# A change to a kernel

A Trainium2 kernel in raw Bass. Each change is traced through the code before it is run; then its result is given, and at the end why.

## The inputs

The reference program's inputs, by name, type and shape:

~~~text
x: float32 [8, 128, 128]
ctx_768: float32 [8, 77, 96]
L0_xattn_q_w: float32 [128, 128]
L0_xattn_q_b: float32 [128]
L0_xattn_kv_w: float32 [96, 256]
L0_xattn_kv_b: float32 [256]
L0_xattn_proj_w: float32 [128, 128]
L0_xattn_proj_b: float32 [128]
L0_ffn_norm_scale: float32 [128]
L0_ffn_wg: float32 [128, 16]
L0_ffn_bg: float32 [16]
L0_ffn_w1: float32 [16, 128, 256]
L0_ffn_b1: float32 [16, 256]
L0_ffn_w2: float32 [16, 128, 128]
L0_ffn_b2: float32 [16, 128]
L1_xattn_Wq: float32 [128, 1024]
L1_xattn_Wk: float32 [96, 1024]
L1_xattn_Wv: float32 [96, 1024]
L1_xattn_Wo: float32 [1024, 128]
L1_xattn_bo: float32 [128]
L1_ffn_Wr: float32 [128, 8]
L1_ffn_br: float32 [8]
L1_ffn_W1: float32 [8, 128, 512]
L1_ffn_b1: float32 [8, 512]
L1_ffn_W2: float32 [8, 512, 128]
L1_ffn_b2: float32 [8, 128]
~~~

## The kernel

This version passes the check below. Parts that the changes do not touch are left out, as marked.

~~~python
from contextlib import ExitStack
import numpy as np
import concourse.bass as bass
from concourse import mybir
ALU = mybir.AluOpType
ACT = mybir.ActivationFunctionType
F32 = mybir.dt.float32
I32 = mybir.dt.int32
U32 = mybir.dt.uint32
AX_X = mybir.AxisListType.X
B = 8
T = 128
D = 128
M = 77
DC = 96
NH = 16
HD = (8, 64)
VW = 32
NG = 4
GH = NH // NG
GM = GH * M
E = (16, 8)
TOPK = (4, 1)
REGION = 8
UNIT = (2, 1)
# ... lines 26 to 44 left out
C_HEAD = C_IOTA + 48
C_RB = C_HEAD + 4
# ... lines 47 to 53 stand in the diff
    c[:, C_ID:C_ID + 128] = np.eye(128)
    c[:, C_LT:C_LT + 128] = p[:, None] < p[None, :]
# ... lines 56 to 72 stand in the diff
        ("xnT", 6, 0): "S0", ("logits", 6, 0): "S1", ("rank", 6, 0): "S2",
        ("xnT", 7, 0): "S3", ("logits", 7, 0): "S0", ("rank", 7, 0): "S1"}
def bank_of(what, layer, b, n=0):
    if layer and (what, b, n) in LAST:
        return LAST[what, b, n]
    return BANK[layer]["pv"][n] if what == "pv" else BANK[layer][what]
def plan_banks():
    job, count = {}, {}
    def use(bank, *what):
        count[bank] = count.get(bank, 0) + 1
        job[(bank, *what)] = count[bank]
# ... lines 84 to 91 left out
    def scores(layer, b):
        for g in range(NG):
            use(f"S{g}", "scores", layer, b, g)
    def product(what, layer, b, n=0):
        use(bank_of(what, layer, b, n), what, layer, b, n)
    def transposed(layer, b, g):
        use(f"T{g % 2}", "pT", layer, b, g)
# ... lines 99 to 127 stand in the diff
            transposed(1, b, 0)
# ... lines 129 to 184 left out
        for bank, share in LOOP_SHARE.items():
# ... lines 186 to 203 left out
    base(1)
# ... lines 205 to 211 stand in the diff
    xs_dram = nc.dram_tensor("dispatched", [rows, D], F32, kind="Internal").ap()
    ys_dram = [nc.dram_tensor(f"expert_out{n}", [UNITS[n] * UNIT[n] * 128, D], F32, kind="Internal").ap() for n in range(2)]
    with ExitStack() as ctx:
        def sb(name, shape, dt=F32):
# ... lines 216 to 226 stand in the diff
        X = sb("X", [128, B, D])
# ... lines 228 to 267 left out
        scratch = sb("scratch", [128, 2 * NG * GM])
# ... lines 269 to 274 stand in the diff
        OT = sb("OT", [128, 8, 128])
        XNT = sb("XNT", [128, 128])
        zeros = sb("zeros", [128, 128])
# ... lines 278 to 281 left out
        rstd = sb("rstd", [128, B])
# ... lines 283 to 289 stand in the diff
        vsum = sb("vsum", [128, B])
        vrec = sb("vrec", [128, B])
        gates = sb("gates", [128, B, 4])
# ... lines 293 to 301 stand in the diff
        mexp = sb("mexp", [128, 64])
# ... lines 303 to 307 left out
        region_shift = sb("region_shift", [128, 16])
        red = sb("red", [128, B, 4])
        yslot = sb("yslot", [128, B, 4], U32)
        gfT = sb("gfT", [16, B * 128])
        G = sb("G", [128, 2, 4, 128])
# ... lines 313 to 320 left out
        ld_b = sem("ld_b")
# ... lines 322 to 329 left out
        zeroed = [sem(f"zeroed{n}") for n in range(REGION + 1)]
        xb_ready = sem("xb_ready")
        ln_stats = sem("ln_stats")
# ... lines 333 to 338 stand in the diff
        vdif_ready = sem("vdif_ready")
        vexp_ready = sem("vexp_ready")
        mask_ready = sem("mask_ready")
        slot_ready = sem("slot_ready")
        scattered = [sem(f"scattered{n}") for n in range(2)]
        gf_ready = sem("gf_ready")
# ... lines 345 to 347 left out
        yslot_ready = sem("yslot_ready")
# ... lines 349 to 361 left out
        def J(b, *what):
            return job[(b, *what)]
# ... lines 364 to 371 stand in the diff
            return f"S{q % 4}"
# ... lines 373 to 377 left out
        def unit_count(layer, i, d, q, ring=1):
# ... lines 379 to 457 left out
        def _(pool):
            steps = [0]
            def link(ins):
                steps[0] += 1
                ins.then_inc(pool_step, 1)
                pool.wait_ge(pool_step, steps[0])
# ... lines 464 to 505 left out
            for b in range(B + 2):
# ... lines 507 to 514 stand in the diff
                    scatter(0, b - 2)
# ... lines 516 to 553 left out
            pool.wait_ge(freed["O"], J("O", "table", 1))
            pool.wait_ge(scattered[1], 16 * B * TOPK[1])
            expert_loop(pool, expert_steps(1), 1, 0)
            pool.wait_ge(yslot_ready, 2)
# ... lines 558 to 563 left out
        def _(act):
            act.dma_start(C[:], cst).then_inc(ld_a, 16)
# ... lines 566 to 571 stand in the diff
            act.wait_ge(ld_a, LD_A)
            act.wait_ge(ones_v, 1)
            for n in range(2):
                bk = ("O", "M")[n]
                copy_out(bk, J(bk, "v0", n), V0[:, 4 * n:4 * n + 4, :, 0:8],
# ... lines 577 to 593 stand in the diff
                if b > 0:
                    act.wait_ge(filled["M"], J("M", "q", b - 1, 1))
                copy_out("M", J("M", "xT", b), XT1[:], bank["M"][:, 0:128])
            def q_out(b, n):
                if b >= 2:
                    act.wait_ge(filled["S3"], J("S3", "scores", 1, b - 2, 3))
# ... lines 600 to 607 stand in the diff
                    pk, done = product("proj", layer, b - 1) if b else product("proj", 0, B - 1)
# ... lines 609 to 615 left out
            def xnT_out(layer, b):
                bk, use = product("xnT", layer, b)
                if b > 0 or layer:
# ... lines 619 to 629 stand in the diff
                for n in range(start, start + count):
                    bk = f"S{n % 4}"
                    c, half = n // 2, n % 2
                    act.wait_ge(filled[bk], J(bk, "k1", n))
                    for k in range(2):
                        r = slice(64 * k, 64 * k + 64)
                        ins = nc.scalar.activation(K1[r, c, k, 308 * half:308 * half + 308], bank[bk][r, 0:308],
# ... lines 637 to 680 stand in the diff
                    xT_out(b + 1)
                    pT_out(1, b, 1)
# ... lines 683 to 686 left out
# ... lines 687 to 700 stand in the diff
                oT_out(1, B - 2, 1)
                pT_out(1, B - 1, 2)
                pT_out(1, B - 1, 3)
# ... lines 704 to 714 stand in the diff
                    copy_out(bk, J(bk, "gT", layer, n), gfT[0:E[layer], 512 * n:512 * n + 512],
                             bank[bk][0:E[layer], :])
            attention_0()
            k1_out(8, 2)
# ... lines 719 to 724 stand in the diff
                def step(i, p, first, last):
                    if not last:
# ... lines 727 to 730 left out
                        tb = tbank(p)
                        act.wait_ge(filled[tb], unit_use(tb, layer, i, 0, p))
# ... lines 733 to 777 left out
            for b in range(B):
                act.wait_ge(combined, B + b + 1)
                act.dma_start(out[b], X[:, b, :]).then_inc(out_done, 16)
        @block.vector
        def _(dve):
            steps = [0]
            def link(ins):
                steps[0] += 1
                ins.then_inc(dve_step, 1)
                dve.wait_ge(dve_step, steps[0])
            def stats(src, b):
# ... lines 789 to 794 stand in the diff
# ... lines 795 to 805 left out
            for b in range(B):
                nc.vector.tensor_scalar(XA[:, b, :], X[:, b, :], mv[:, b, 0:1], rstd[:, b:b + 1],
                                        ALU.subtract, ALU.mult).then_inc(xa_ready, 1)
# ... lines 809 to 823 stand in the diff
                    .then_inc(freed[bk], 1)
# ... lines 825 to 850 left out
            def normed(layer, b):
                dve.wait_ge(rt_rstd, layer * B + b + 1)
                if layer == 0:
                    link(nc.vector.tensor_scalar(XF[:, b, :], XR[:, b, :], mv[:, b, 0:1], rstd[:, b:b + 1],
                                                 ALU.subtract, ALU.mult))
                    nc.vector.scalar_tensor_tensor(XN[:, b, :], XF[:, b, :], rrms[:, b:b + 1], ns_sb[:],
                                                   ALU.mult, ALU.mult).then_inc(xn_ready, 1)
                else:
                    nc.vector.tensor_scalar(XN[:, b, :], XR[:, b, :], mv[:, b, 0:1], rstd[:, b:b + 1],
                                            ALU.subtract, ALU.mult).then_inc(xn_ready, 1)
            def choose(layer, b):
# ... lines 862 to 864 left out
# ... lines 865 to 899 stand in the diff
                rows = G[:, b % 2, :, :] if layer == 0 else G[:, b // 4, b % 4:b % 4 + 1, :]
# ... lines 901 to 914 left out
            def attn_norm(b):
                dve.wait_ge(ln_rstd, 1 + b + 1)
# ... lines 917 to 964 stand in the diff
# ... lines 965 to 984 left out
            def tables(layer):
# ... lines 986 to 990 left out
# ... lines 991 to 1003 stand in the diff
                dve.wait_ge(freed["O"], J("O", "count", layer))
                nc.vector.tensor_scalar(act_bc[0:nc_, :], C[0:nc_, C_ONE:C_ONE + 128], act_c[0:nc_, :], None, ALU.mult)\
                    .then_inc(act_ready, 1)
                dve.wait_ge(filled["O"], J("O", "pos", layer))
                nc.vector.tensor_copy(pos_c[0:nc_, :], bank["O"][0:nc_, 0:1]).then_inc(freed["O"], 1)
                dve.wait_ge(freed["O"], J("O", "pos", layer))
                nc.vector.tensor_scalar(ohj[0:nc_, 0:nt], C[0:nc_, C_IOTA:C_IOTA + nt], pos_c[0:nc_, :],
                                        act_c[0:nc_, :], ALU.is_equal, ALU.mult).then_inc(ohj_ready, 1)
                dve.wait_ge(filled["O"], J("O", "table", layer))
                nc.vector.tensor_scalar(table[0:1, 0:nt], bank["O"][0:1, 0:nt], float(REGION * e), None, ALU.add)
                ins = nc.vector.tensor_copy(table[0:1, nt:2 * nt], bank["O"][0:1, nt:2 * nt])
# ... lines 1015 to 1040 stand in the diff
                    dve.wait_ge(filled[bk], J(bk, "b2", layer, n))
# ... lines 1042 to 1044 left out
                dve.wait_ge(freed["T1"], J("T1", "b2", layer, 1))
# ... lines 1046 to 1048 left out
            def expert_steps(layer):
                def step(i, p, first, last):
# ... lines 1051 to 1061 left out
                    if scaled:
                        d, q = scaled
                        number = unit_count(0, i, d, q)
# ... lines 1065 to 1100 left out
        def _(pe):
            def use(bk, n):
                if n > 1:
                    pe.wait_ge(freed[bk], n - 1)
                return bank[bk]
# ... lines 1106 to 1140 left out
            def scores(layer, b, groups=range(NG)):
                if layer == 0 and b % 4 == 0 and groups[0] == 0:
                    pe.wait_ge(freed[f"T{b // 4}"], J(f"T{b // 4}", "q0", b // 4))
                    pe.wait_ge(freed[f"T{b // 4}"], J(f"T{b // 4}", "k0", b // 4))
                if layer == 1:
                    pe.wait_ge(freed["M"], J("M", "q", b, groups[-1] // 2))
                    if b == 0:
                        pe.wait_ge(keys1_zeroed, 2)
                        pe.wait_ge(keys1_half, 1)
                        for n in range(4):
                            pe.wait_ge(freed[f"S{n}"], J(f"S{n}", "k1", 12 + n))
                for g in groups:
                    o = use(f"S{g}", J(f"S{g}", "scores", layer, b, g))
                    if layer == 0:
                        r = slice(32 * g, 32 * g + 32)
                        ins = nc.tensor.matmul(o[:, 0:GM], QT0[r, T * b:T * b + T],
                                               KX0[r, :, M * b:M * b + M], start=True, stop=True)
                    else:
                        for c in (2 * g, 2 * g + 1):
                            ins = nc.tensor.matmul(o[:, 2 * M * (c % 2):2 * M * (c % 2 + 1)], QT1[:, b % 2, c, :],
                                                   K1[:, c, :, M * b:M * b + M], start=True, stop=True)
                    ins.then_inc(filled[f"S{g}"], 1)
# ... lines 1163 to 1174 stand in the diff
                    for m in range(2):
                        pe.wait_ge(freed[("O", "M")[m]], J(("O", "M")[m], "v0", m))
                if layer == 1 and b == 0 and g == 0:
                    pe.wait_ge(ones_v, 2)
                    for m in range(4):
                        pe.wait_ge(freed[f"S{m}"], J(f"S{m}", "v1", 12 + m))
                tb = f"T{g % 2}"
                pe.wait_ge(freed[tb], J(tb, "pT", layer, b, g))
                d = HD[1] + 1
                for j in range(GH):
                    h = GH * g + j
                    pt = PT[:, g, 128 * j:128 * j + 128]
                    if layer:
                        ins = nc.tensor.matmul(bank[bk][:, d * j:d * j + d], pt, V1[:, b, h, :], start=True, stop=True)
# ... lines 1189 to 1199 stand in the diff
            def outT(layer, b, n):
                bk, number = product("oT", layer, b, n)
# ... lines 1202 to 1212 left out
            def proj(layer, b):
                bk, number = product("proj", layer, b)
                o = use(bk, number)
                for n in range(1 + layer):
# ... lines 1217 to 1224 stand in the diff
                        ins = nc.tensor.matmul(o[:, 0:128], OT[:, c, :], Wo_sb[:, c, :], start=(c == 0), stop=(c == 7))
                ins.then_inc(filled[bk], 1)
            def xnT(layer, b):
                bk, number = product("xnT", layer, b)
                o = use(bk, number)
                pe.wait_ge(xn_ready, layer * B + b + 1)
                nc.tensor.transpose(o[:, 0:128], XN[:, b, :], ident).then_inc(filled[bk], 1)
            def logits(layer, b):
                bk, number = product("logits", layer, b)
# ... lines 1234 to 1238 left out
            def rank(layer, b):
                bk, number = product("rank", layer, b)
# ... lines 1241 to 1249 stand in the diff
                pe.wait_ge(xa_ready, B + b + 1)
                nc.tensor.transpose(o[:, 0:128], XA[:, b, :], ident).then_inc(filled["M"], 1)
# ... lines 1252 to 1268 left out
            def attention_0():
# ... lines 1270 to 1279 stand in the diff
                        k1(5, 1)
                    if routed:
                        xnT(0, b - 2)
# ... lines 1283 to 1315 stand in the diff
                    last, routed = 0 <= b - 1, 0 <= b - 2
# ... lines 1317 to 1365 left out
            def tables(layer):
# ... lines 1367 to 1378 left out
                nc.tensor.matmul(ps[0:n, 0:1], C[0:n, C_LT:C_LT + n], act_c[0:n, :], start=True, stop=True)\
                    .then_inc(filled["O"], 1)
# ... lines 1381 to 1384 left out
                nc.tensor.matmul(ps[0:1, 0:nt], C[0:n, o + 1:o + 2], ohj[0:n, 0:nt], start=True, stop=True)
                nc.tensor.matmul(ps[0:1, nt:2 * nt], C[0:n, o + 2:o + 3], ohj[0:n, 0:nt], start=True, stop=True)\
                    .then_inc(filled["O"], 1)
                ps = use("M", J("M", "start", layer))
                nc.tensor.matmul(ps[:, 0:e], act_bc[0:n, :], C[0:n, o + 3:o + 3 + e], start=True, stop=True)\
                    .then_inc(filled["M"], 1)
            def base(layer):
                e = E[layer]
                for m in range(2):
                    ps = use(f"T{m}", J(f"T{m}", "gT", layer, m))
                    pe.wait_ge(gf_ready, layer + 1)
# ... lines 1396 to 1398 left out
                for m in range(2):
# ... lines 1400 to 1403 left out
                                               b2_l[layer][:], start=True, stop=True)
# ... lines 1405 to 1410 stand in the diff
            def expert_steps(layer):
                unit = UNIT[layer]
                def step(i, p, first, last):
                    if not last:
                        tb = tbank(p)
                        pe.wait_ge(freed[tb], unit_use(tb, layer, i, 0, p) - 1)
# ... lines 1417 to 1424 left out
                    if where:
                        d, q = where
                        tb, hbk = tbank(q), hbank(q)
# ... lines 1428 to 1470 left out
            tables(1)
# ... lines 1472 to 1478 stand in the diff
           L1_xattn_Wq, L1_xattn_Wk, L1_xattn_Wv, L1_xattn_Wo, L1_xattn_bo,
# ... lines 1480 to 1488 left out
    arrays = {
# ... lines 1490 to 1495 stand in the diff
        "kv_b": a(L0_xattn_kv_b).reshape(2, 128).T,
# ... lines 1497 to 1518 left out
    build(nc, out=out, **aps)
    r = run_bass_kernel_spmd(nc, [{f"{k}_dram": v for k, v in arrays.items()}], core_ids=[0])
    return r.results[0]["out_dram"]
~~~

## The check

Each version is built for the chip and then run in the instruction-level simulator with its race detector on. The run must end, and the outputs must be finite and agree with the reference within bounds. A version can fail by a data race, a semaphore race, a deadlock, NaN or inf, wrong values, a read of memory that it has not written, or a refusal by the build. The simulator fills memory that was never written with NaN and refuses most reads of bytes that still belong to an earlier tile.

## Change 1, to the kernel above

~~~diff
--- before.py
+++ after.py
@@ -47,7 +47,8 @@
 C_PL = C_RB + 16
 C_PL_W = 3 + 16
 C_NH = C_PL + 2 * C_PL_W
-C_ALL = C_NH + 1
+C_RS = C_NH + 1
+C_ALL = C_RS + 32
 def shape_constants():
     c = np.zeros((128, C_ALL), np.float32)
     p = np.arange(128)
@@ -56,17 +57,24 @@
     c[:, C_ONE:C_ONE + 128] = 1
     c[:, C_IOTA:C_IOTA + 48] = np.arange(48)
     c[:, C_HEAD:C_HEAD + 4] = (p[:, None] % 32) // 8 == np.arange(4)[None, :]
-    c[:, C_RB:C_RB + 16] = np.arange(16) * REGION * 128
+    c[0, C_RB:C_RB + 16] = np.arange(16) * REGION * 128
     for layer in range(2):
         o = C_PL + layer * C_PL_W
         e, t = p // CAND[layer], p % CAND[layer]
-        c[:, o] = 128 * UNIT[layer] * t
+        c[:, o] = 128 * UNIT[layer] * t + REGION * 128 * e
+        c[:, C_RS + 16 * layer:C_RS + 16 * layer + E[layer]] = REGION * 128 * np.arange(E[layer])
         c[:, o + 1] = REGION * e + UNIT[layer] * t - REGION * E[layer]
         c[:, o + 2] = e
         c[:, o + 3:o + 3 + E[layer]] = 128 * UNIT[layer] * (e[:, None] < np.arange(E[layer])[None, :])
     c[:, C_NH] = -0.5
     return c
-BANK = ({"xnT": "M", "pv": "OOOO", "u": "O", "oT": "M", "logits": "M", "proj": "M", "rank": "M"},
+def head_rows():
+    c = np.zeros((128, GH, M), np.float32)
+    for p in range(128):
+        if p % 32 < GH:
+            c[p, p % 32] = 1
+    return c
+BANK = ({"xnT": "T0", "u": "O", "oT": "T1", "logits": "M", "proj": "M", "rank": "M"},
         {"xT": "M", "q": "M", "xnT": "O", "pv": "OMMO", "oT": "O", "logits": "O", "proj": "M", "rank": "O"})
 LAST = {("oT", 6, 1): "M", ("pv", 7, 0): "S0", ("pv", 7, 1): "S1", ("pv", 7, 2): "S2", ("pv", 7, 3): "S3",
         ("xnT", 5, 0): "T0", ("logits", 5, 0): "T1", ("rank", 5, 0): "T1", ("oT", 7, 0): "O", ("oT", 7, 1): "T0",
@@ -99,29 +107,27 @@
     def attention_0():
         for b in range(B + 2):
             now, last, routed = b < B, 0 <= b - 1 < B, 0 <= b - 2 < B
+            if now:
+                transposed(0, b, 0)
+                transposed(0, b, 1)
             if last:
                 product("u", 0, b - 1)
-            if now:
-                transposed(0, b, 0)
             if routed:
                 product("xnT", 0, b - 2)
-            if now:
-                transposed(0, b, 1)
-                product("pv", 0, b)
+            if b + 1 < B:
+                scores(0, b + 1)
             if last:
                 product("oT", 0, b - 1)
             if now:
                 transposed(0, b, 2)
             if routed:
                 product("logits", 0, b - 2)
+            if now:
+                transposed(0, b, 3)
             if last:
                 product("proj", 0, b - 1)
-            if now:
-                transposed(0, b, 3)
             if routed:
                 product("rank", 0, b - 2)
-            if b + 1 < B:
-                scores(0, b + 1)
     def attention_1():
         for b in range(B - 1):
             last, routed = 0 <= b - 1, 0 <= b - 2
@@ -205,7 +211,7 @@
     return job
 EARLY = (2, 0)
 LOOP_SHARE = {"T0": 2, "T1": 2, "S0": 4, "S1": 4, "S2": 4, "S3": 4, "O": 2, "M": 2}
-def build(nc, x, ctxT, cst, q_w, q_b, kv_w, kv_b, proj_w, proj_b, norm_s, wg, bg, wp0, b2_0,
+def build(nc, x, ctxT, cst, ind, q_w, q_b, kv_w, kv_b, proj_w, proj_b, norm_s, wg, bg, wp0, b2_0,
           Wq, Wk, Wv, Wo, bo, Wr, br, wp1, b2_1, out):
     job = plan_banks()
     rows = (REGION * E[0] + 2) * 128
@@ -216,11 +222,13 @@
             return ctx.enter_context(nc.sbuf_tensor(name, shape, dt))
         def sem(name):
             return ctx.enter_context(nc.semaphore(name))
-        bank = {n: ctx.enter_context(nc.psum_tensor(f"bank_{n}", [128, 512], F32))
-                for n in ("S0", "S1", "S2", "S3", "T0", "T1", "O", "M")}
+        bank_S = ctx.enter_context(nc.psum_tensor("bank_S", [128, NG, 512], F32))
+        bank = {f"S{g}": bank_S[:, g, :] for g in range(NG)}
+        bank |= {n: ctx.enter_context(nc.psum_tensor(f"bank_{n}", [128, 512], F32)) for n in ("T0", "T1", "O", "M")}
         filled = {n: sem(f"filled_{n}") for n in bank}
         freed = {n: sem(f"freed_{n}") for n in bank}
         C = sb("C", [128, C_ALL])
+        ind_sb = sb("ind_sb", [128, GM])
         ident = C[:, C_ID:C_ID + 128]
         before = C[:, C_LT:C_LT + 128]
         ones = C[:, C_ONE:C_ONE + 128]
@@ -269,6 +277,8 @@
         P = scratch[:].rearrange("p (s g c) -> p s g c", s=2, g=NG)
         PT = sb("PT", [M, NG, GH * 128])
         negmax = sb("negmax", [128, NG, GH])
+        NM = sb("NM", [128, 2, 2, 128])
+        NMT = sb("NMT", [128, 128])
         recip = sb("recip", [128, NG, NH])
         UT = sb("UT", [128, 512])
         OS = sb("OS", [128, 2, NH * 64])
@@ -283,7 +293,7 @@
         rms = sb("rms", [128, B])
         rrms = sb("rrms", [128, B])
         lg = sb("lg", [128, 16])
-        top8 = sb("top8", [128, 8])
+        top8 = sb("top8", [128, B, 8])
         idx8 = sb("idx8", [128, 8], U32)
         vdif = sb("vdif", [128, B, 8])
         vexp = sb("vexp", [128, B, 8])
@@ -293,9 +303,7 @@
         hot = sb("hot", [128, B, 4, 16])
         mask = sb("mask", [128, B, 16])
         mcum = sb("mcum", [128, B, 16])
-        posm = sb("posm", [128, 16])
-        prod = sb("prod", [128, 4, 16])
-        slot_f = sb("slot_f", [128, B, 4])
+        prod = sb("prod", [128, 2, 4, 16])
         slot_u = sb("slot_u", [128, B, 4], U32)
         gfp = sb("gfp", [128, B, 4, 16])
         gf = sb("gf", [128, B, 16])
@@ -333,6 +341,13 @@
         ln_rstd = sem("ln_rstd")
         xa_ready = sem("xa_ready")
         exp_done = sem("exp_done")
+        nm_zeroed = sem("nm_zeroed")
+        nm_ready = sem("nm_ready")
+        nmT_filled = sem("nmT_filled")
+        nmT_ready = sem("nmT_ready")
+        biased = sem("biased")
+        pv_done = sem("pv_done")
+        ut_ready = sem("ut_ready")
         rt_stats = sem("rt_stats")
         rt_rstd = sem("rt_rstd")
         xn_ready = sem("xn_ready")
@@ -364,8 +379,10 @@
         def product(what, layer, b, n=0):
             bk = bank_of(what, layer, b, n)
             return bk, J(bk, what, layer, b, n)
-        def pvjob(layer, b, g):
-            return product("pv", layer, b, g if layer else 0)
+        def chosen(layer, b):
+            return hot[:, b, 0, 0:E[1]] if layer else mask[:, b, :]
+        def count_before(b, e):
+            return mcum[:, b - 1, 0:e] if b else C[:, C_RB:C_RB + e]
         def tbank(q):
             return f"T{q % 2}"
         def hbank(q):
@@ -507,8 +524,7 @@
                 if 0 <= b - 1 < B:
                     route_rstd(0, b - 1)
                 if b == B + 1:
-                    bk, n = pvjob(0, B - 1, 0)
-                    pool.wait_ge(filled[bk], n)
+                    pool.wait_ge(pv_done, NG * B)
                     pool.wait_ge(rt_rstd, B)
                     nc.gpsimd.memset(K1[64:128, 0:4, 0, :], 0.0).then_inc(keys1_zeroed, 1)
                 if 0 <= b - 2 < B:
@@ -566,6 +582,7 @@
             act.dma_start(ctx_sb[:], ctxT).then_inc(ld_a, 16)
             act.dma_start(kvw_sb[:], kv_w).then_inc(ld_a, 16)
             act.dma_start(kvb_sb[:], kv_b).then_inc(ld_a, 16)
+            act.dma_start(ind_sb[:], ind).then_inc(ld_b, 16)
             def copy_out(bk, n, dst, src, func=ACT.Copy, **kw):
                 act.wait_ge(filled[bk], n)
                 nc.scalar.activation(dst, src, func, **kw).then_inc(freed[bk], 1)
@@ -577,17 +594,26 @@
                          bank[bk][0:M, :].rearrange("p (b h d) -> p b h d", b=4, h=NH))
             copy_out("S0", J("S0", "xT0", 0), XT0[:, 0:512], bank["S0"][:])
             copy_out("T0", J("T0", "q0", 0), QT0[:, 0:512], bank["T0"][:], ACT.Identity, bias=qb_sb[:, 0:1])
-            def exps(layer, b, g):
-                act.wait_ge(freed[f"S{g}"], J(f"S{g}", "scores", layer, b, g))
+            def exps_0(b, g):
+                act.wait_ge(biased, NG * b + g + 1)
+                nc.scalar.activation(P[:, b % 2, g, :], bank[f"S{g}"][:, 0:GM], ACT.Exp, scale=float(HD[0]) ** -0.5)\
+                    .then_inc(freed[f"S{g}"], 1)
+            def nm_out(b, m):
+                rows = slice(64 * m, 64 * m + 64)
+                act.wait_ge(nmT_filled, 2 * b + m + 1)
+                nc.scalar.activation(NMT[rows, :], bank[f"S{2 * m}"][rows, 384:512], ACT.Copy).then_inc(nmT_ready, 1)
+            def exps(b, g):
+                act.wait_ge(freed[f"S{g}"], J(f"S{g}", "scores", 1, b, g))
                 pg = P[:, b % 2, g, :]
-                nc.scalar.activation(pg, pg, ACT.Exp, scale=float(HD[layer]) ** -0.5).then_inc(exp_done, 1)
+                nc.scalar.activation(pg, pg, ACT.Exp, scale=float(HD[1]) ** -0.5).then_inc(exp_done, 1)
             def pT_out(layer, b, g):
-                if b > 0:
-                    bk, n = pvjob(layer, b - 1, g)
+                if layer and b > 0:
+                    bk, n = product("pv", 1, b - 1, g)
                     act.wait_ge(filled[bk], n)
                 elif layer:
-                    bk, n = pvjob(0, B - 1, g)
-                    act.wait_ge(filled[bk], n)
+                    act.wait_ge(pv_done, NG * B)
+                elif b > 0:
+                    act.wait_ge(pv_done, NG * (b - 1) + g + 1)
                 bk = f"T{g % 2}"
                 copy_out(bk, J(bk, "pT", layer, b, g), PT[:, g, :], bank[bk][0:M, :])
             def xT_out(b):
@@ -600,8 +626,8 @@
                 copy_out("M", J("M", "q", b, n), QT1[:, b % 2, 4 * n:4 * n + 4, :],
                          bank["M"][:, :].rearrange("p (c t) -> p c t", c=4))
             def uT_out(b):
-                bk, use = product("pv", 0, b)
-                copy_out(bk, use, UT[:], bank[bk][:])
+                act.wait_ge(pv_done, NG * (b + 1))
+                nc.scalar.activation(UT[:], bank["O"][:], ACT.Copy).then_inc(ut_ready, 1)
             def oT_out(layer, b, n):
                 bk, use = product("oT", layer, b, n)
                 if b > 0 or layer:
@@ -619,11 +645,10 @@
                     lk, done = product("logits", layer, b - 1) if b else product("logits", 0, B - 1)
                     act.wait_ge(filled[lk], done)
                 copy_out(bk, use, XNT[:], bank[bk][:, 0:128])
-            def gate_exps(layer, b):
-                act.wait_ge(vdif_ready, layer * B + b + 1)
+            def gate_exps(layer):
+                act.wait_ge(vdif_ready, layer + 1)
                 w = (4, 8)[layer]
-                nc.scalar.activation(vexp[:, b, 0:w], vdif[:, b, 0:w], ACT.Exp,
-                                     accum_out=vsum[:, b:b + 1]).then_inc(vexp_ready, 1)
+                nc.scalar.activation(vexp[:, :, 0:w], vdif[:, :, 0:w], ACT.Exp).then_inc(vexp_ready, 1)
             def k1_out(start, count):
                 if start == 0:
                     act.wait_ge(keys1_zeroed, 1)
@@ -637,44 +662,41 @@
                                                    ACT.Copy)
                     ins.then_inc(freed[bk], 1)
             def attention_0():
-                for g in range(NG):
-                    exps(0, 0, g)
+                def shifted_exps(b, m):
+                    nm_out(b, m)
+                    for g in (2 * m, 2 * m + 1):
+                        exps_0(b, g)
+                shifted_exps(0, 0)
+                shifted_exps(0, 1)
                 for b in range(B + 2):
                     now, following, last, routed = b < B, b + 1 < B, 0 <= b - 1 < B, 0 <= b - 2 < B
-                    if last:
-                        uT_out(b - 1)
                     if now:
                         pT_out(0, b, 0)
+                        pT_out(0, b, 1)
                     if b == B + 1:
                         k1_out(5, 1)
                     if routed:
                         xnT_out(0, b - 2)
                     if not now:
                         k1_out(0 if b == B else 6, 1)
-                    if now:
-                        pT_out(0, b, 1)
-                    if following:
-                        exps(0, b + 1, 0)
                     if last:
                         oT_out(0, b - 1, 0)
                     if b == B:
                         k1_out(1, 1)
                     if now:
                         pT_out(0, b, 2)
+                        pT_out(0, b, 3)
                     if following:
-                        exps(0, b + 1, 1)
-                    if routed:
-                        gate_exps(0, b - 2)
+                        shifted_exps(b + 1, 0)
+                    if now:
+                        uT_out(b)
+                    if following:
+                        shifted_exps(b + 1, 1)
                     if not now:
                         k1_out(2 if b == B else 7, 3 if b == B else 1)
-                    if now:
-                        pT_out(0, b, 3)
-                    if following:
-                        exps(0, b + 1, 2)
-                        exps(0, b + 1, 3)
             def attention_1():
                 for g in range(NG):
-                    exps(1, 0, g)
+                    exps(0, g)
                 for b in range(B - 1):
                     last, routed = 0 <= b - 1, 0 <= b - 2
                     pT_out(1, b, 0)
@@ -687,14 +709,13 @@
                     pT_out(1, b, 2)
                     if last:
                         oT_out(1, b - 1, 1)
-                    exps(1, b + 1, 0)
+                    exps(b + 1, 0)
                     pT_out(1, b, 3)
-                    exps(1, b + 1, 1)
+                    exps(b + 1, 1)
                     if routed:
                         xnT_out(1, b - 2)
-                        gate_exps(1, b - 2)
-                    exps(1, b + 1, 2)
-                    exps(1, b + 1, 3)
+                    exps(b + 1, 2)
+                    exps(b + 1, 3)
                 pT_out(1, B - 1, 0)
                 pT_out(1, B - 1, 1)
                 oT_out(1, B - 2, 0)
@@ -704,11 +725,9 @@
                 xnT_out(1, B - 3)
                 oT_out(1, B - 1, 0)
                 oT_out(1, B - 1, 1)
-                gate_exps(1, B - 3)
                 xnT_out(1, B - 2)
                 xnT_out(1, B - 1)
-                gate_exps(1, B - 2)
-                gate_exps(1, B - 1)
+                gate_exps(1)
             def gT_out(layer):
                 for n in range(2):
                     bk = f"T{n}"
@@ -719,6 +738,7 @@
             nc.scalar.activation(K1[0:64, 0:4, 1, :], C[0:64, None, C_IOTA:C_IOTA + 1].to_broadcast([64, 4, B * M]),
                                  ACT.Copy).then_inc(keys1_half, 1)
             k1_out(10, 6)
+            gate_exps(0)
             def expert_steps(layer):
                 unit = UNIT[layer]
                 w = 128 * unit
@@ -789,6 +809,7 @@
                 link(nc.vector.bn_stats(st6[:, b, :], src))
                 return nc.vector.bn_aggr(mv[:, b, :], st6[:, b, :])
             nc.vector.memset(warm[:], 0.0).then_inc(warm_ready, 1)
+            nc.vector.memset(NM[:], 0.0).then_inc(nm_zeroed, 1)
             for b in range(B):
                 dve.wait_ge(ld_x[b // 4], 16)
                 ins = stats(X[:, b, :], b)
@@ -809,15 +830,24 @@
             dve.wait_ge(filled["S1"], J("S1", "xT0", 1))
             nc.vector.tensor_copy(XT0[:, 512:1024], bank["S1"][:]).then_inc(freed["S1"], 1)
             keys_out(1)
-            def shift(layer, b, g):
+            def maxima(b, m):
+                for g in (2 * m, 2 * m + 1):
+                    dve.wait_ge(filled[f"S{g}"], J(f"S{g}", "scores", 0, b, g))
+                if b == 0:
+                    dve.wait_ge(nm_zeroed, 1)
+                nm = NM[:, b % 2, m, 64 * m:64 * m + 64].rearrange("p (g w) -> p g w", w=32)
+                nc.vector.tensor_reduce(nm[:, :, 0:GH],
+                                        bank_S[:, 2 * m:2 * m + 2, 0:GM].rearrange("p g (h m) -> p g h m", h=GH),
+                                        AX_X, ALU.max, negate=True).then_inc(nm_ready, 1)
+            def shift(b, g):
                 bk = f"S{g}"
                 sc = bank[bk][:, 0:GM].rearrange("p (h m) -> p h m", h=GH)
-                dve.wait_ge(filled[bk], J(bk, "scores", layer, b, g))
+                dve.wait_ge(filled[bk], J(bk, "scores", 1, b, g))
                 link(nc.vector.tensor_reduce(negmax[:, g, :], sc, AX_X, ALU.max, negate=True))
                 tb = f"T{g % 2}"
                 if b >= 2:
-                    dve.wait_ge(filled[tb], J(tb, "pT", layer, b - 2, g))
-                elif layer:
+                    dve.wait_ge(filled[tb], J(tb, "pT", 1, b - 2, g))
+                else:
                     dve.wait_ge(filled[tb], J(tb, "pT", 0, B - 2 + b, g))
                 nc.vector.tensor_tensor(P[:, b % 2, g, :].rearrange("p (h m) -> p h m", h=GH), sc,
                                         negmax[:, g, :, None].to_broadcast([128, GH, M]), ALU.add)\
@@ -865,35 +895,25 @@
                 nc.vector.tensor_tensor(lg[:, 0:e], bank[bk][:, 0:e], br_l[layer][:, 0:e], ALU.add)\
                     .then_inc(freed[bk], 1)
                 dve.wait_ge(freed[bk], n)
-                link(nc.vector.max(top8[:], lg[:, 0:e]))
-                link(nc.vector.max_index(idx8[:], top8[:], lg[:, 0:e]))
-                src = top8[:, 0:4] if layer == 0 else lg[:, 0:8]
-                nc.vector.tensor_scalar(vdif[:, b, 0:(4, 8)[layer]], src, top8[:, 0:1], None, ALU.subtract)\
-                    .then_inc(vdif_ready, 1)
+                link(nc.vector.max(top8[:, b, :], lg[:, 0:e]))
+                link(nc.vector.max_index(idx8[:], top8[:, b, :], lg[:, 0:e]))
                 link(nc.vector.tensor_tensor(hot[:, b, 0:k, 0:e],
                                              C[:, None, C_IOTA:C_IOTA + e].to_broadcast([128, k, e]),
                                              idx8[:, 0:k, None].to_broadcast([128, k, e]), ALU.is_equal))
                 if k > 1:
                     link(nc.vector.tensor_reduce(mask[:, b, 0:e],
                                                  hot[:, b, 0:k, 0:e].rearrange("p k e -> p e k"), AX_X, ALU.add))
-                else:
-                    link(nc.vector.tensor_copy(mask[:, b, 0:e], hot[:, b, 0, 0:e]))
-                if b == 0:
-                    nc.vector.tensor_copy(mcum[:, b, 0:e], mask[:, b, 0:e]).then_inc(mask_ready, 1)
-                else:
-                    nc.vector.tensor_tensor(mcum[:, b, 0:e], mcum[:, b - 1, 0:e], mask[:, b, 0:e], ALU.add)\
-                        .then_inc(mask_ready, 1)
+                nc.vector.tensor_tensor(mcum[:, b, 0:e], count_before(b, e), chosen(layer, b), ALU.add)\
+                    .then_inc(mask_ready, 1)
             def place(layer, b):
                 e, k = E[layer], TOPK[layer]
                 bk, n = product("rank", layer, b)
                 dve.wait_ge(filled[bk], n)
-                nc.vector.tensor_tensor(posm[:, 0:e], bank[bk][:, 0:e], C[:, C_RB:C_RB + e], ALU.add)\
+                nc.vector.tensor_tensor(prod[:, b % 2, 0:k, 0:e], hot[:, b, 0:k, 0:e],
+                                        bank[bk][:, None, 0:e].to_broadcast([128, k, e]), ALU.mult)\
                     .then_inc(freed[bk], 1)
                 dve.wait_ge(freed[bk], n)
-                link(nc.vector.tensor_tensor(prod[:, 0:k, 0:e], hot[:, b, 0:k, 0:e],
-                                             posm[:, None, 0:e].to_broadcast([128, k, e]), ALU.mult))
-                link(nc.vector.tensor_reduce(slot_f[:, b, 0:k], prod[:, 0:k, 0:e], AX_X, ALU.add))
-                nc.vector.tensor_copy(slot_u[:, b, 0:k], slot_f[:, b, 0:k]).then_inc(slot_ready, 1)
+                nc.vector.tensor_reduce(slot_u[:, b, 0:k], prod[:, b % 2, 0:k, 0:e], AX_X, ALU.max).then_inc(slot_ready, 1)
             def combine(layer, b):
                 k = TOPK[layer]
                 dst = (X2, X)[layer]
@@ -917,48 +937,42 @@
                 nc.vector.tensor_scalar(XA[:, b, :], X2[:, b, :], mv[:, b, 0:1], rstd[:, b:b + 1],
                                         ALU.subtract, ALU.mult).then_inc(xa_ready, 1)
             def attention_0():
-                shift(0, 0, 0)
-                shift(0, 0, 1)
+                maxima(0, 0)
+                maxima(0, 1)
                 dve.wait_ge(filled["T1"], J("T1", "q0", 1))
                 nc.vector.tensor_scalar(QT0[:, 512:1024], bank["T1"][:], qb_sb[:, 0:1], None, ALU.add)\
                     .then_inc(freed["T1"], 1)
-                shift(0, 0, 2)
-                shift(0, 0, 3)
                 for b in range(B + 2):
                     following, last, routed = b + 1 < B, 0 <= b - 1 < B, 0 <= b - 2 < B
                     if last:
                         pv_out(0, b - 1, 0)
                     if following:
-                        shift(0, b + 1, 0)
-                        shift(0, b + 1, 1)
+                        maxima(b + 1, 0)
+                        maxima(b + 1, 1)
                     if routed:
                         choose(0, b - 2)
                     if last:
                         proj_out(0, b - 1)
-                    if following:
-                        shift(0, b + 1, 2)
                     if routed:
                         place(0, b - 2)
-                    if following:
-                        shift(0, b + 1, 3)
                     if last:
                         normed(0, b - 1)
             def attention_1():
                 for g in range(NG):
-                    shift(1, 0, g)
+                    shift(0, g)
                 for b in range(B - 1):
                     last, routed = 0 <= b - 1, 0 <= b - 2
                     if b + 2 < B:
                         combine(0, b + 2)
                     pv_out(1, b, 0)
-                    shift(1, b + 1, 0)
-                    shift(1, b + 1, 1)
+                    shift(b + 1, 0)
+                    shift(b + 1, 1)
                     pv_out(1, b, 1)
-                    shift(1, b + 1, 2)
+                    shift(b + 1, 2)
                     pv_out(1, b, 2)
                     if routed:
                         choose(1, b - 2)
-                    shift(1, b + 1, 3)
+                    shift(b + 1, 3)
                     pv_out(1, b, 3)
                     if b + 2 < B:
                         attn_norm(b + 2)
@@ -991,13 +1005,9 @@
                 nc.vector.tensor_copy(mexp[:].rearrange("p (e t) -> p e t", t=cand),
                                       mcum[:, B - 1, 0:e, None].to_broadcast([128, e, cand]))\
                     .then_inc(mexp_ready, 1)
-                dve.wait_ge(vexp_ready, layer * B + B)
-                link(nc.vector.reciprocal(vrec[:], vsum[:]))
-                if k > 1:
-                    link(nc.vector.tensor_tensor(gates[:, :, 0:k], vexp[:, :, 0:k],
-                                                 vrec[:, :, None].to_broadcast([128, B, k]), ALU.mult))
-                else:
-                    link(nc.vector.tensor_copy(gates[:, :, 0], vrec[:]))
+                w = (4, 8)[layer]
+                nc.vector.tensor_tensor(vdif[:, :, 0:w], top8[:, :, 0:w], top8[:, :, 0:1].to_broadcast([128, B, w]),
+                                        ALU.subtract).then_inc(vdif_ready, 1)
                 dve.wait_ge(filled["O"], J("O", "count", layer))
                 nc.vector.tensor_tensor(act_c[0:nc_, :], bank["O"][0:nc_, 0:1], C[0:nc_, o:o + 1], ALU.is_gt)\
                     .then_inc(freed["O"], 1)
@@ -1015,26 +1025,30 @@
                 ins.then_inc(freed["O"], 1)
                 dve.wait_ge(freed["O"], J("O", "table", layer))
                 dve.wait_ge(filled["M"], J("M", "start", layer))
-                nc.vector.tensor_tensor(region_shift[:, 0:e], bank["M"][:, 0:e], C[:, C_RB:C_RB + e], ALU.subtract)\
+                rs = C_RS + 16 * layer
+                nc.vector.tensor_tensor(region_shift[:, 0:e], bank["M"][:, 0:e], C[:, rs:rs + e], ALU.subtract)\
                     .then_inc(freed["M"], 1)
                 dve.wait_ge(freed["M"], J("M", "start", layer))
-                for b in range(B):
-                    ins = nc.vector.tensor_tensor(gfp[:, b, 0:k, 0:e], hot[:, b, 0:k, 0:e],
-                                                  region_shift[:, None, 0:e].to_broadcast([128, k, e]), ALU.mult)
-                link(ins)
-                for b in range(B):
-                    ins = nc.vector.tensor_reduce(red[:, b, 0:k], gfp[:, b, 0:k, 0:e], AX_X, ALU.add)
-                link(ins)
-                nc.vector.tensor_tensor(yslot[:, :, 0:k], red[:, :, 0:k], slot_f[:, :, 0:k], ALU.add)\
-                    .then_inc(yslot_ready, 1)
-                for b in range(B):
-                    ins = nc.vector.tensor_tensor(gfp[:, b, 0:k, 0:e], hot[:, b, 0:k, 0:e],
-                                                  gates[:, b, 0:k, None].to_broadcast([128, k, e]), ALU.mult)
-                link(ins)
-                for b in range(B):
-                    ins = nc.vector.tensor_reduce(gf[:, b, 0:e], gfp[:, b, 0:k, 0:e].rearrange("p k e -> p e k"),
-                                                  AX_X, ALU.add)
-                ins.then_inc(gf_ready, 1)
+                bk = B * k
+                hot_r, gfp_r = (t[:, :, 0:k, 0:e].rearrange("p b k e -> p (b k) e") if k > 1 else t[:, :, 0, 0:e]
+                                for t in (hot, gfp))
+                red_r, slot_r, yslot_r, gate_r = (t[:, :, 0:k].rearrange("p b k -> p (b k)") if k > 1 else t[:, :, 0]
+                                                  for t in (red, slot_u, yslot, gates))
+                link(nc.vector.tensor_tensor(gfp_r, hot_r, region_shift[:, None, 0:e].to_broadcast([128, bk, e]), ALU.mult))
+                link(nc.vector.tensor_reduce(red_r, gfp_r, AX_X, ALU.add))
+                nc.vector.tensor_tensor(yslot_r, red_r, slot_r, ALU.add).then_inc(yslot_ready, 1)
+                dve.wait_ge(vexp_ready, layer + 1)
+                link(nc.vector.tensor_reduce(vsum[:], vexp[:, :, 0:w], AX_X, ALU.add))
+                link(nc.vector.reciprocal(vrec[:], vsum[:]))
+                link(nc.vector.tensor_tensor(gates[:, :, 0:k], vexp[:, :, 0:k],
+                                             vrec[:, :, None].to_broadcast([128, B, k]), ALU.mult))
+                if k > 1:
+                    link(nc.vector.tensor_tensor(gfp_r, hot_r, gate_r[:, :, None].to_broadcast([128, bk, e]), ALU.mult))
+                    nc.vector.tensor_reduce(gf[:, :, 0:e], gfp[:, :, 0:k, 0:e].rearrange("p b k e -> p b e k"),
+                                            AX_X, ALU.add).then_inc(gf_ready, 1)
+                else:
+                    nc.vector.tensor_tensor(gf[:, :, 0:e], hot_r, gate_r[:, :, None].to_broadcast([128, bk, e]), ALU.mult)\
+                        .then_inc(gf_ready, 1)
             def base(layer):
                 for n in range(2):
                     bk = f"T{n}"
@@ -1163,12 +1177,15 @@
             def probsT(layer, b, g):
                 bk = f"T{g % 2}"
                 o = use(bk, J(bk, "pT", layer, b, g))
-                pe.wait_ge(exp_done, NG * (B * layer + b) + g + 1)
+                if layer:
+                    pe.wait_ge(exp_done, NG * b + g + 1)
+                else:
+                    pe.wait_ge(freed[f"S{g}"], J(f"S{g}", "scores", 0, b, g))
                 for j in range(GH):
                     ins = nc.tensor.transpose(o[0:M, 128 * j:128 * j + 128], P[:, b % 2, g, M * j:M * j + M], ident)
                 ins.then_inc(filled[bk], 1)
             def pv(layer, b, g):
-                bk, n = pvjob(layer, b, g)
+                bk, n = product("pv", 1, b, g) if layer else product("u", 0, b)
                 if layer or g == 0:
                     use(bk, n)
                 if layer == 0 and b == 0 and g == 0:
@@ -1189,11 +1206,26 @@
                     else:
                         ins = nc.tensor.matmul(bank[bk][VW * j:VW * j + VW, 128 * g:128 * g + 128], V0[:, b, h, :], pt,
                                                start=True, stop=True)
-                if layer or g == NG - 1:
-                    ins.then_inc(filled[bk], 1)
+                ins.then_inc(filled[bk] if layer else pv_done, 1)
+            def shiftT(b, m):
+                if b == 0:
+                    pe.wait_ge(nm_zeroed, 1)
+                pe.wait_ge(nm_ready, 2 * b + m + 1)
+                nc.tensor.matmul(bank[f"S{2 * m}"][:, 384:512], NM[:, b % 2, m, :], ident, is_transpose=True,
+                                 start=False, stop=True, skip_group_check=True).then_inc(nmT_filled, 1)
+            def bias(b, m):
+                if b == 0:
+                    pe.wait_ge(ld_b, LD_B)
+                pe.wait_ge(nmT_ready, 2 * b + m + 1)
+                for g in (2 * m, 2 * m + 1):
+                    r = slice(32 * g, 32 * g + 32)
+                    nc.tensor.matmul(bank[f"S{g}"][:, 0:GM], NMT[r, :], ind_sb[r, :], start=False, stop=True,
+                                     skip_group_check=True)\
+                        .then_inc(biased, 1)
             def uT(b):
                 bk, number = product("u", 0, b)
-                o = use(bk, number)
+                o = bank[bk]
+                pe.wait_ge(ut_ready, b + 1)
                 for g in range(NG):
                     ins = nc.tensor.transpose(o[:, 128 * g:128 * g + 128], UT[:, 128 * g:128 * g + 128], ident)
                 ins.then_inc(filled[bk], 1)
@@ -1217,8 +1249,6 @@
                     tk, done = product("oT", layer, b, n)
                     pe.wait_ge(freed[tk], done)
                 if layer == 0:
-                    if b == 0:
-                        pe.wait_ge(ld_b, LD_B)
                     ins = nc.tensor.matmul(o[:, 0:128], OT[:, 0, :], pw_sb[:], start=True, stop=True)
                 else:
                     for c in range(8):
@@ -1241,9 +1271,8 @@
                 o = use(bk, number)
                 e = E[layer]
                 pe.wait_ge(mask_ready, layer * B + b + 1)
-                ins = nc.tensor.matmul(o[:, 0:e], before, mask[:, b, 0:e], start=True, stop=(b == 0))
-                if b > 0:
-                    ins = nc.tensor.matmul(o[:, 0:e], ones, mcum[:, b - 1, 0:e], start=False, stop=True)
+                nc.tensor.matmul(o[:, 0:e], before, chosen(layer, b), start=True, stop=False)
+                ins = nc.tensor.matmul(o[:, 0:e], ones, count_before(b, e), start=False, stop=True)
                 ins.then_inc(filled[bk], 1)
             def xT(b):
                 o = use("M", J("M", "xT", b))
@@ -1270,10 +1299,9 @@
                 for b in range(B + 2):
                     now, following, last = b < B, b + 1 < B, 0 <= b - 1 < B
                     routed = 0 <= b - 2 < B
-                    if following:
-                        scores(0, b + 1)
                     if now:
                         probsT(0, b, 0)
+                        probsT(0, b, 1)
                     if last:
                         uT(b - 1)
                     if b == B + 1:
@@ -1283,33 +1311,41 @@
                     if not now:
                         k1(0 if b == B else 6, 1)
                     if now:
-                        probsT(0, b, 1)
                         pv(0, b, 0)
+                    if following:
+                        scores(0, b + 1)
                     if last:
                         outT(0, b - 1, 0)
                     if b == B:
                         k1(1, 1)
                     if now:
+                        pv(0, b, 1)
                         probsT(0, b, 2)
                     if routed:
                         logits(0, b - 2)
+                    if now:
+                        probsT(0, b, 3)
+                    if following:
+                        shiftT(b + 1, 0)
                     if not now:
                         k1(2 if b == B else 7, 1)
                     if now:
-                        pv(0, b, 1)
+                        pv(0, b, 2)
                     if last:
                         proj(0, b - 1)
                     if b == B:
                         k1(3, 1)
+                    if following:
+                        bias(b + 1, 0)
+                        shiftT(b + 1, 1)
                     if now:
-                        probsT(0, b, 3)
-                        pv(0, b, 2)
+                        pv(0, b, 3)
+                    if following:
+                        bias(b + 1, 1)
                     if routed:
                         rank(0, b - 2)
                     if b == B:
                         k1(4, 1)
-                    if now:
-                        pv(0, b, 3)
                 k1(8, 2)
             def attention_1():
                 for b in range(B - 1):
@@ -1405,6 +1441,9 @@
                     ins.then_inc(filled[f"T{m}"], 1)
             scores(0, 0)
             q0(1)
+            for m in range(2):
+                shiftT(0, m)
+                bias(0, m)
             attention_0()
             tables(0)
             k1(12, 4)
@@ -1472,7 +1511,7 @@
             expert_loop(pe, expert_steps(1), 1, LAG_Y[1])
             base(1)
 LD_A = 16 * 6
-LD_B = 16 * 6
+LD_B = 16 * 7
 LD_C = 16 * 8
 def kernel(x, ctx_768, L0_xattn_q_w, L0_xattn_q_b, L0_xattn_kv_w, L0_xattn_kv_b, L0_xattn_proj_w, L0_xattn_proj_b,
            L0_ffn_norm_scale, L0_ffn_wg, L0_ffn_bg, L0_ffn_w1, L0_ffn_b1, L0_ffn_w2, L0_ffn_b2,
@@ -1490,6 +1529,7 @@
         "x": a(x),
         "ctxT": a(ctx_768).reshape(B * M, DC).T,
         "cst": shape_constants(),
+        "ind": head_rows().reshape(128, GM),
         "q_w": a(L0_xattn_q_w),
         "q_b": a(L0_xattn_q_b).reshape(128, 1),
         "kv_w": a(L0_xattn_kv_w),
~~~

### Trace

1. Hunks in order.
- Constants: `C_RS` is added, `C_RB` moves to partition 0 only, column `o` gains `REGION*128*e`, and `head_rows` is new.
- `BANK[0]`: xnT in T0, oT in T1, u in O, no pv. The `attention_0` plan is reordered.
- Memory: `bank_S` covers four banks. `ind_sb`, `NM` and `NMT` are new; `top8` and `prod` grow; `posm` and `slot_f` go.
- Semaphores: `nm_zeroed`, `nm_ready`, `nmT_filled`, `nmT_ready`, `biased`, `pv_done`, `ut_ready`.
- Pool waits on `pv_done`.
- ACT: `exps_0`, `nm_out`, `uT_out`, one `gate_exps` per layer.
- DVE: `maxima`, `choose`, `place`, `tables`.
- PE: `shiftT`, `bias`, `pv`, `uT`, `rank`, new order. `LD_B` becomes 16*7.

2. Rank arithmetic. `ones` times `C_RB` sums the partitions, so the base must stand in one row: `c[0, C_RB...]` gives 1024e once. For b=0 `mcum` is base plus mask; for b=7 it still holds one base. Rank is therefore base plus earlier tokens. The count is total + 1024e, compared with `128*UNIT*t + REGION*128*e`; the base cancels. `region_shift` subtracts `C_RS`, which is 1024e on every partition. Correct for both layers.

3. PSUM. `bank_S` is 4*512*4 = 8192 B per partition, exactly four banks; four more single banks make eight. `maxima` reads two banks in one instruction, and the Trainium skill's advanced-details page says trn2 allows that. Its shapes are [128,2,4,77] in and [128,2,4] out.

4. Do the accumulate bits behave in `shiftT` and `bias`? `scores(0,b)` is one start=True matmul of 128 output rows per bank. By the Trainium skill's PSUM page this clears all 512 columns of the bank and sets 0:308. The fp32 transpose to 384:512 with start=False meets clear bits and overwrites. `bias` on 0:308 meets set bits and adds. The next batch's scores clear again, so batch 1 does not add to batch 0's transposed maxima.

5. Which rows carry the maxima? `NM[..., m, 64*m+32*(g%2)+w]` has w < 4; transposed, that is row 32g+w. `nm_out` copies rows 64m to 64m+63, and `bias` uses rows 32g to 32g+31 with `ind_sb` selecting head p%32. The sum is score − max. Only copied rows of NMT are read. All other NM columns come from the memset, and both PE and DVE wait for `nm_zeroed`.

6. Collisions on S banks. For b=0, m=0: DVE reads S0,S1 and incs `nm_ready` to 1. `shiftT` writes S0 after it; ACT reads S0 after `nmT_filled` 1; `bias` writes S0 then S1 after `nmT_ready` 1; `exps_0` reads after `biased` 1 and 2. For b=4, m=1 the values are 10, 10, 10, 19, 20. For b=7 they end at 16 and 32. `scores(0,b+1)` waits for `freed`, incremented by `exps_0`. `bias` and scores on one bank share row tile g; the full-height transpose is separated from both by semaphores.

7. Buffer reuse. `maxima(b+1)` writes NM slot (b+1)%2 after scores b+1 are filled, behind `shiftT(b-1)` on PE, whose matmuls complete in order. `nm_out(b,m)` follows `shiftT(b,m)`, itself behind `bias(b-1,m)`. `exps_0(b)` overwrites P of b−2 after `biased`, behind `probsT(b-2)`.

8. Is bank O safe now that pv and u share one job? `pv(b,0)` waits for u(b−1) freed; four pvs raise `pv_done` to 4(b+1). `uT_out` reads O and incs `ut_ready` to b+1; `uT` waits for exactly that, then overwrites O and fills it. DVE frees it at the head of trip b+1, before `pv(b+1,0)` needs it. The body of DVE's `pv_out` is left out.

9. Bank job order against PE, trip b: T0 takes pT0, xnT, pT2; T1 takes pT1, oT, pT3; M takes logits, proj, rank. PE issues the same sequences. ACT drains pT0, pT1, xnT, oT, pT2, pT3 in that order too.

10. Deadlock in a middle trip? PE's `bias(b+1,0)` needs `nm_out(b+1,0)`, which ACT reaches after pT3. ACT's `uT_out(b)` needs `pv(b,3)`, which PE reaches after `shiftT(b+1,1)`; that needs only DVE's maxima. `bias(b+1,1)` then waits for ACT's second `nm_out`, after `uT_out`. DVE `choose` needs logits, issued before any of these, and `place` needs rank, last on PE. No cycle. At b=8, `following` is false on all engines; k1(0) waits for `exps_0(7,0)`. `uT_out(7)` has already waited for `pv_done` 32 before ACT writes K1.

11. Removed waits. The `ld_b` wait left `proj`, but `bias(0,0)` takes it earlier on PE with 112; `ind` supplies the seventh 16. `pT_out` in layer 0 waits `pv_done` 4(b−1)+g+1, right for PT[g]; layer 1 at b=0 waits for 32. `exp_done` now counts layer 1 only, matching `NG*b+g+1`.

12. Gates. `vdif` is computed once in `tables`; ACT reaches `gate_exps(0)` after `k1_out(10, 6)`. Is that circular? PE's k1(12,4) follows its `tables(0)`, which needs DVE only up to `region_shift`; DVE's `vexp_ready` wait comes after that and after yslot. No printed PE line before k1(12,4) waits for `gf_ready`. Layer 1: `top8` holds all eight logits sorted, so the sum is unchanged, and vexp[0]=1 makes vexp*vrec the old gate. vdif is rewritten only after DVE saw `vexp_ready` 1.

13. `place`: one-hot times a nonnegative rank, so max equals the old sum; the output goes straight to U32 with values below 2^24. A max is not low-precision accumulation. `yslot` adds fp32 red and U32 slot; the vector engine converts integers to fp32, exact here. `wait_ge(freed[bk], n)` orders prod before its reduce. The merged views: hot and gates are full for k=4 and sliced for k=1, so the rearranges are legal. Each dependent op is linked.

14. Space: ind_sb 1232 + NM 2048 + NMT 512 + C 128 + top8 224 + prod 256, less 192, is about 4.2 KB. The total is not printed, so it stays open.

15. Weighing: no fault follows from the printed lines. The riskiest access is the start=False transpose and bias into banks that DVE and ACT also read; `nm_ready`, `nmT_ready` and `biased` close it. Residual doubts are the mixed-dtype operands, the transpose flags at build and left-out users of pv. The forecast is that it passes.

Verdict before the run: it passes the check (chance of passing: 77 in 100).

### Result

The version passed the check. It also gave the right result on a Trainium2 chip.

## Why change 1 passed

A near version failed with a data race:

~~~text
PsumBankConflict: PSUM bank conflict (core 0): PE WRITE(bank_M) and the earlier Activation READ(bank_M) both use PSUM bank 7, partitions 0-31, and nothing orders them: the earlier instruction is Activation instruction #20 and engine PE is only synchronized with Activation instructions through #18.
Prior Instruction I-1589 : ACT Activation wait:S[filled_N0]>=2 out=[dt.float32@NMT_set:[[128, 64], [1, 128]]] in=[dt.float32@bank_M_set:[[512, 64], [1, 128]], 0, 1, 0] func=ActivationFunctionType.Copy  update:S[freed_N0]++1
[cut]
~~~

From that version to this one (the hunks that bear on the fault; 9 others are left out):

~~~diff
--- before.py
+++ after.py
@@ -75,5 +75,5 @@
             c[p, p % 32] = 1
     return c
-BANK = ({"xnT": "X", "u": "O", "oT": "X", "logits": "Y", "proj": "Y", "rank": "Y"},
+BANK = ({"xnT": "T0", "u": "O", "oT": "T1", "logits": "M", "proj": "M", "rank": "M"},
         {"xT": "M", "q": "M", "xnT": "O", "pv": "OMMO", "oT": "O", "logits": "O", "proj": "M", "rank": "O"})
 LAST = {("oT", 6, 1): "M", ("pv", 7, 0): "S0", ("pv", 7, 1): "S1", ("pv", 7, 2): "S2", ("pv", 7, 3): "S3",
@@ -228,5 +226,4 @@
         bank = {f"S{g}": bank_S[:, g, :] for g in range(NG)}
         bank |= {n: ctx.enter_context(nc.psum_tensor(f"bank_{n}", [128, 512], F32)) for n in ("T0", "T1", "O", "M")}
-        bank |= {n: bank["M"][:, 128 * i:128 * i + 128] for i, n in enumerate(("N0", "N1", "X", "Y"))}
         filled = {n: sem(f"filled_{n}") for n in bank}
         freed = {n: sem(f"freed_{n}") for n in bank}
@@ -347,4 +344,6 @@
         nm_zeroed = sem("nm_zeroed")
         nm_ready = sem("nm_ready")
+        nmT_filled = sem("nmT_filled")
+        nmT_ready = sem("nmT_ready")
         biased = sem("biased")
         pv_done = sem("pv_done")
@@ -602,5 +601,6 @@
             def nm_out(b, m):
                 rows = slice(64 * m, 64 * m + 64)
-                copy_out(f"N{m}", J(f"N{m}", "shift", b), NMT[rows, :], bank[f"N{m}"][rows, :])
+                act.wait_ge(nmT_filled, 2 * b + m + 1)
+                nc.scalar.activation(NMT[rows, :], bank[f"S{2 * m}"][rows, 384:512], ACT.Copy).then_inc(nmT_ready, 1)
             def exps(b, g):
                 act.wait_ge(freed[f"S{g}"], J(f"S{g}", "scores", 1, b, g))
@@ -1210,14 +1209,13 @@
                 ins.then_inc(filled[bk] if layer else pv_done, 1)
             def shiftT(b, m):
-                o = use(f"N{m}", J(f"N{m}", "shift", b))
                 if b == 0:
-                    pe.wait_ge(freed["M"], J("M", "v0", 1))
                     pe.wait_ge(nm_zeroed, 1)
                 pe.wait_ge(nm_ready, 2 * b + m + 1)
-                nc.tensor.transpose(o[:, :], NM[:, b % 2, m, :], ident).then_inc(filled[f"N{m}"], 1)
+                nc.tensor.matmul(bank[f"S{2 * m}"][:, 384:512], NM[:, b % 2, m, :], ident, is_transpose=True,
+                                 start=False, stop=True, skip_group_check=True).then_inc(nmT_filled, 1)
             def bias(b, m):
                 if b == 0:
                     pe.wait_ge(ld_b, LD_B)
-                pe.wait_ge(freed[f"N{m}"], J(f"N{m}", "shift", b))
+                pe.wait_ge(nmT_ready, 2 * b + m + 1)
                 for g in (2 * m, 2 * m + 1):
                     r = slice(32 * g, 32 * g + 32)
@@ -1339,14 +1337,14 @@
                         k1(3, 1)
                     if following:
+                        bias(b + 1, 0)
                         shiftT(b + 1, 1)
-                        bias(b + 1, 0)
                     if now:
                         pv(0, b, 3)
+                    if following:
+                        bias(b + 1, 1)
                     if routed:
                         rank(0, b - 2)
                     if b == B:
                         k1(4, 1)
-                    if following:
-                        bias(b + 1, 1)
                 k1(8, 2)
             def attention_1():
~~~

The likeliest break is a PSUM bank shared by two engines at different columns. Each S bank holds scores in columns 0:308, and S0 and S2 now also hold transposed maxima in `384:512`. PE writes both, DVE reads scores, and ACT reads both. By the Trainium skill's PSUM page two engines collide per bank and quadrant, whatever the columns.

The order holds. `maxima` increments `nm_ready` before `shiftT` writes. `nm_out` waits for `nmT_filled`. The next PE write to that bank is `bias`, behind `pe.wait_ge(nmT_ready, 2 * b + m + 1)`. `exps_0` follows `biased`, and the next scores wait for `freed`.

The near version cut bank M into N0, N1, X and Y, each with its own `filled` and `freed`. The message shows ACT reading N0 at `filled_N0` 2, so b=1, m=0, while PE writes bank_M, ordered only through Activation #18. The write is likely `shiftT(1, 1)` into N1: it stood before `bias(1, 0)`, the first PE instruction to wait for that N0 read. The passing version puts m=0 in S0 and m=1 in S2, moves `bias(b + 1, 0)` ahead of `shiftT(b + 1, 1)`, and gives bank M one semaphore pair, with xnT in T0 and oT in T1.

Both start=False writes are sound because the one start=True scores matmul clears the bank's bits: 384:512 is overwritten and 0:308 is accumulated onto.

The trace in hindsight. The forecast was right. Step 6 decided it: it follows `nm_ready`, `nmT_ready` and `biased` per bank, and its values recount (10, 10, 10, 19, 20 for b=4, m=1; 16 and 32 for b=7). Step 4 settles the accumulate bits and step 9 the bank jobs. The open space sum of step 14 (4208 bytes) and the build doubts of step 15, mixed dtypes and transpose flags, are settled by the pass and the chip run. Step 2's count matmul and step 8's `pv_out` body rested on left-out lines.

To carry over. When a change puts several products into columns of one PSUM bank, check for each bank and quadrant that every PE write waits for the last ACT or DVE access to any column of it; separate semaphores per column slice do not order the slices against each other.
